# A change to a kernel

A Trainium2 kernel in Tile for eight cores. Each change is traced through the code before it is run; then its result is given, and at the end why.

## The inputs

From the reference program:

~~~python
kernel_name = 'mk_audio_tower_d1_tok_audfeat256_r4_b3420e'
~~~

The reference program's inputs, by name, type and shape, before any split over the cores:

~~~text
x: bfloat16 [64, 256, 128]
L0_tok_filt: bfloat16 [8, 128]
L0_tok_W_k: bfloat16 [1024, 64]
L0_tok_b_k: bfloat16 [64]
L0_attn_x_mix: bfloat16 [6, 64]
L0_attn_W_r: bfloat16 [64, 64]
L0_attn_W_k: bfloat16 [64, 64]
L0_attn_W_v: bfloat16 [64, 64]
L0_attn_W_o: bfloat16 [64, 64]
L0_attn_A_w: bfloat16 [64, 64]
L0_attn_B_w: bfloat16 [64, 64]
L0_attn_b_w: bfloat16 [64]
L0_attn_A_a: bfloat16 [64, 64]
L0_attn_B_a: bfloat16 [64, 64]
L0_attn_b_a: bfloat16 [64]
L0_attn_A_g: bfloat16 [64, 128]
L0_attn_B_g: bfloat16 [128, 64]
L0_attn_k_k: bfloat16 [64]
L0_attn_k_a: bfloat16 [64]
L0_attn_r_k: bfloat16 [64]
L0_attn_gn_w: bfloat16 [64]
L0_attn_gn_b: bfloat16 [64]
L0_ffn_gamma: bfloat16 [64]
L0_ffn_beta: bfloat16 [64]
L0_ffn_Wr: bfloat16 [64, 8]
L0_ffn_br: bfloat16 [8]
L0_ffn_W1: bfloat16 [8, 64, 128]
L0_ffn_b1: bfloat16 [8, 128]
L0_ffn_W2: bfloat16 [8, 128, 64]
L0_ffn_b2: bfloat16 [8, 64]
~~~

## The kernel

This version passes the check below. Parts that the changes do not touch are left out, as marked.

~~~python
import numpy as np
import ml_dtypes
import concourse.bass as bass
from concourse import mybir
F32 = mybir.dt.float32
F16 = mybir.dt.float16
BF16 = mybir.dt.bfloat16
I32 = mybir.dt.int32
U16 = mybir.dt.uint16
ACT = mybir.ActivationFunctionType
OP = mybir.AluOpType
DECAY_SCALE = -0.6065306597126334
KSH = 56.0 * float(np.log(2.0))
NLEV = 7
def _bc(ap, dim, n):
    shape = list(ap.shape)
    shape[dim] = n
    return ap.broadcast_to(shape)
def input_shard_spec():
    return {"x": (("core_a", "core_b", "hbm"), None, None)}
def _consts():
    i = np.arange(128)
    ident = np.eye(128)
# ... lines 24 to 26 left out
    avg2 = np.zeros((128, 2))
# ... lines 28 to 32 left out
    cdup = np.tile(c64, (2, 2))
    idup = np.tile(np.eye(64), (2, 2))
# ... lines 35 to 40 left out
    for n in range(NLEV):
        s = 1 << n
        j = np.array([c for c in range(128) if (c // s) % 2 == 0])
        m = ((i[:, None] // (2 * s)) == (j[None, :] // (2 * s))) & ((i[:, None] // s) % 2 == 1)
        lev.append(m.astype(np.uint16))
    masks = np.concatenate([maskA] + lev, axis=1)
    return pack, masks
def kernel(tc, ins, outs):
    nc = tc.nc
    out = outs[0]
    pack, masks = _consts()
    c_pack = nc.inline_tensor(pack, name="cpack")
    c_id = nc.inline_tensor(np.eye(128).astype(ml_dtypes.bfloat16), name="cid")
    c_mask = nc.inline_tensor(masks, name="cmask")
    c_fill = nc.inline_tensor(np.tile(np.eye(128), (1, 8)).astype(np.float16), name="cfill")
    A = lambda n: ins["L0_attn_" + n]
    Fn = lambda n: ins["L0_ffn_" + n]
    x = ins["x"]
    SHARE = {"he0": ("big", 2), "he1": ("big", 2)}
    for a, b in (("og", "t1"), ("amt", "sgt"), ("r16", "tw"), ("sqo", "sqk"), ("sqh", "sqk"), ("h2s", "asb"), ("yg", "tw"), ("repa", "rep"),
                 ("repo", "rep"), ("reph", "rep"), ("gt6", "gt"), ("gt7", "gt"), ("svb", "gt"), ("sq", "sqk"), ("repk", "sgt")):
        SHARE[a] = (b, 1)
    for j in range(8):
# ... lines 64 to 68 left out
    ) as pp0, tc.psum_pool(name="ps1", bufs=3) as pp1, tc.psum_pool(name="ps2", bufs=2) as pp2:
        pools = [pp0, pp1, pp2]
        def psq(q, shape, dt=F32):
            return pools[q].tile(shape, dt, name=f"ps{q}", tag=f"ps{q}")
        def ctile(shape, dt, name):
            return cp.tile(shape, dt, name=name)
        xtok = [ctile([128, 2, 4, 128], BF16, f"xtok{q}") for q in range(2)]
        def xload(q, eng):
            for hh in range(2):
                eng.dma_start(
                    out=xtok[q][:, hh], in_=x[4 * hh + 2 * q : 4 * hh + 2 * q + 2, :, :].flatten().rearrange("(p f) -> p f", p=128)
                )
        identb = ctile([128, 128], BF16, "identb")
        wk = ctile([128, 8, 64], BF16, "wk")
        filt = ctile([8, 128], BF16, "filt")
        cpk = ctile([128, pack.shape[1]], F16, "cpk")
        NBIG = 7
        ident, cblk, tri, ones128, blkc, cdup, idup = (cpk[:, 128 * k : 128 * k + 128] for k in range(NBIG))
        avg2f = cpk[:, 128 * NBIG : 128 * NBIG + 2]
        d8 = cpk[0:64, 128 * NBIG + 2 : 128 * NBIG + 10]
        wall = ctile([64, 8, 64], BF16, "wall")
        aat = ctile([64, 64], BF16, "aat")
        ba = ctile([64, 64], BF16, "ba")
        bsrc = ctile([64, 5, 64], BF16, "bsrc")
        mk = ctile([128, 512 + 64 * NLEV], U16, "mk")
        xload(0, nc.sync)
        nc.scalar.dma_start(out=identb[:], in_=c_id[:, :])
        nc.scalar.dma_start(out=wk[:], in_=ins["L0_tok_W_k"][:, :].rearrange("(f d) k -> d f k", f=8))
        nc.scalar.dma_start(out=filt[:], in_=ins["L0_tok_filt"][:, :])
        xload(1, nc.sync)
        nc.scalar.dma_start(out=cpk[:], in_=c_pack[:, :])
        nc.sync.dma_start(out=wall[:, 2], in_=A("W_k")[:, :])
        nc.sync.dma_start(out=wall[:, 1], in_=A("A_w")[:, :])
        nc.sync.dma_start(out=wall[:, 3], in_=A("W_v")[:, :])
        nc.sync.dma_start(out=aat[:], in_=A("A_a")[:, :])
        nc.sync.dma_start(out=ba[:], in_=A("B_a")[:, :])
        nc.sync.dma_start(out=wall[:, 0], in_=A("W_r")[:, :])
        nc.sync.dma_start(out=wall[:, 6:8], in_=A("A_g")[:, :].rearrange("k (g m) -> k g m", g=2))
        nc.sync.dma_start(out=bsrc[:, 0], in_=A("B_w")[:, :])
        nc.sync.dma_start(out=bsrc[:, 1:3], in_=A("B_g")[:, :].rearrange("(g k) m -> k g m", g=2))
        nc.sync.dma_start(out=bsrc[:, 3], in_=A("W_o")[:, :])
        nc.sync.dma_start(out=mk[:], in_=c_mask[:, :])
        NA = 9
        vrowa = ctile([NA, 128], BF16, "vrowa")
        vb = lambda ap: _bc(ap.unsqueeze(1), 1, 2)
        mix = A("x_mix")
        nc.gpsimd.dma_start(out=vrowa[0:4, :], in_=vb(mix[0:4, :]))
        nc.gpsimd.dma_start(out=vrowa[4:6, :], in_=vb(mix[3:5, :]))
        nc.gpsimd.dma_start(out=vrowa[6:8, :], in_=vb(_bc(mix[5:6, :], 0, 2)))
        nc.gpsimd.dma_start(out=vrowa[8:9, :], in_=vb(ins["L0_tok_b_k"][:].unsqueeze(0)))
        VN = [A("b_a"), A("k_k"), A("k_a"), A("r_k"), A("gn_w"), A("gn_b"), Fn("gamma"), Fn("beta")]
        NV = len(VN)
        vrow = ctile([NV, 128], BF16, "vrow")
        for k, v in enumerate(VN):
            nc.gpsimd.dma_start(out=vrow[k : k + 1, :], in_=vb(v[:].unsqueeze(0)))
        V_BA, V_KK, V_KA, V_RK, V_GW, V_GB, V_GAM, V_BET = range(NV)
        bwrow = ctile([128, 128], BF16, "bwrow")
        nc.gpsimd.dma_start(out=bwrow[:], in_=_bc(_bc(A("b_w")[:].unsqueeze(0).unsqueeze(1), 0, 128), 1, 2))
        w1 = ctile([128, 8, 128], BF16, "w1")
        w2 = ctile([128, 8, 64], BF16, "w2")
# ... lines 129 to 134 left out
        Asb = [work.tile([128, 4, 8, 128], F16, name=f"Asb{q}", tag=f"big_{q}", bufs=2) for q in range(2)]
        Esb = [[[ctile([128, 4, 128], F16, f"Esb{q}{hh}_{n}") for n in range(NLEV)] for hh in range(2)] for q in range(2)]
        XX = [[ctile([128, 1152], F16, f"XX{q}{hh}") for hh in range(2)] for q in range(2)]
        S0 = [ctile([128, 2, 128], BF16, f"S0{q}") for q in range(2)]
        E2 = [ctile([128, 4, 130], BF16, f"E2{q}") for q in range(2)]
        hs = [ctile([128, 2, 258], F16, f"hs{q}") for q in range(2)]
        hcp = [ctile([128, 512], F16, f"hcp{q}") for q in range(2)]
        xnb = [ctile([128, 512], F16, f"xn{q}") for q in range(2)]
        ygs_ = [ctile([128, 512], F16, f"ygs{q}") for q in range(2)]
        c2 = lambda t: t[:, 0:496].rearrange("p (a b) -> p a b", a=2)
        ysb = [[ctile([128, 4, 64], BF16, f"ysb{q}{hh}") for hh in range(2)] for q in range(2)]
        wbd = ctile([128, 2, 8, 128], F16, "wbd")
        bd = ctile([128, 5, 128], F16, "bd")
        kc = ctile([128, 2], F32, "kc")
        dum = work.tile([128, 512], F16, name="dum", tag="ygb_1", bufs=1)
# ... lines 150 to 154 left out
        for q in range(2):
            nc.vector.memset(hs[q][:, :, 0:1], 0.0)
        act0 = ctile([128, 1], F32, "act0")
        nc.scalar.activation(act0[:], kc[:, 0:1], ACT.Tanh)
        nc.vector.memset(wbd[:], 0.0)
        nc.vector.memset(bd[:], 0.0)
        def fill(q, n):
            for hh in range(2):
                if n < 0:
                    nc.sync.dma_start(out=XX[q][hh][:, 0:1024], in_=c_fill[:, :])
                else:
                    nc.sync.dma_start(out=Esb[q][hh][n][:], in_=c_fill[:, 0:512].rearrange("p (k i) -> p k i", k=4))
        def warm(n):
            wp = psq(2, [128, 512])
            for _ in range(n):
                nc.tensor.matmul(wp[:], lhsT=dum[:, 0:128], rhs=dum[:], start=True, stop=True)
        filtT = ctile([128, 8], BF16, "filtT")
        wc = ctile([128, 8, 64], F16, "wc")
        def xtrans(q):
            tps = []
            for hh in range(2):
                tp = psq(q, [128, 4, 128], BF16)
                for j in range(4):
                    nc.tensor.transpose(tp[:, j], xtok[q][:, hh, j], identb[:])
                tps.append(tp)
            return tps
        def xcopy(q, tps, engs):
            for hh in range(2):
                dst = xT[q][:, hh, 0:512].rearrange("d (p j) -> d j p", j=4)
                (nc.vector.tensor_copy if engs[hh] == "v" else nc.scalar.copy)(dst, tps[hh][:])
        def wtq(q, shape, dt, name):
            tag, n = SHARE.get(name, (name, 1))
            return work.tile(shape, dt, name=f"{name}_{q}", tag=f"{tag}_{q}", bufs=n)
        reps = {}
        def rs_stats(q, sq, nm):
            st = psq(q, [128, 4, 2])
            for c in range(4):
                nc.tensor.matmul(st[:, c], lhsT=sq[:, 128 * c : 128 * c + 128], rhs=avg2[:], start=True, stop=True)
            return st
        def rs_steps(q, st, scale, eps, op, nm, wide=False):
            xx = wtq(q, [128, 8], F32, "nx" + nm)
            yy = wtq(q, [128, 8], F32, "ny" + nm)
            tt = wtq(q, [128, 8], F32, "nt" + nm)
            uu = wtq(q, [128, 8], F32, "nu" + nm)
            rep = wtq(q, [128, 8], F32 if wide else F16, "rp" + nm)
            reps[q, nm] = rep
            V = nc.vector
            return [
                lambda: V.tensor_scalar(xx[:], st[:].rearrange("p a b -> p (a b)"), scale, eps, OP.mult, op),
                lambda: V.tensor_scalar(yy[:].bitcast(I32), xx[:].bitcast(I32), -0.5, 1597463007.0, OP.mult, OP.add),
                lambda: V.tensor_mul(tt[:], yy[:], yy[:]),
                lambda: V.tensor_mul(tt[:], tt[:], xx[:]),
                lambda: V.tensor_scalar(uu[:], tt[:], 0.375, -1.25, OP.mult, OP.add),
                lambda: V.tensor_mul(uu[:], uu[:], tt[:]),
                lambda: V.scalar_tensor_tensor(rep[:], uu[:], 1.875, yy[:], OP.add, OP.mult),
            ]
        def rs_bcast(q, nm, wide=False):
            rep = reps[q, nm]
            bc = psq(q, [128, 512])
            for c in range(4):
                for k in range(2):
                    nc.tensor.matmul(
                        bc[64 * k : 64 * k + 64, 128 * c : 128 * c + 128], lhsT=_bc(rep[:, 2 * c + k : 2 * c + k + 1], 1, 64),
                        rhs=ident32[:] if wide else ident, start=True, stop=True,
                    )
            return bc
        avg2 = ctile([128, 2], BF16, "avg2")
        vec8 = ctile([128, NA], F32, "vec8")
        h_ = [work.tile([128, 512], F16, name=f"h_{q}", tag=f"h_{q}", bufs=1) for q in range(2)]
        aaT = ctile([64, 64], BF16, "aaT")
        vcab = ctile([64, 2, 64], F16, "vcab")
        rm = ctile([64, 2], F32, "rm")
        wm = ctile([64, 2, 8, 64], F16, "wm")
        vec = ctile([128, NV], F32, "vec")
        nkk = ctile([128, 4], F32, "nkk")
        col = lambda k: vec[:, k : k + 1]
        bsf = ctile([64, 5, 64], F16, "bsf")
        rkbd = ctile([128, 128], F16, "rkbd")
        ident32 = ctile([128, 128], F32, "ident32")
        def conv_mm(q, hp, lo, hi):
            for k in range(lo, hi):
                f, hh = divmod(k, 2)
                nc.tensor.matmul(
                    hp[64 * hh : 64 * hh + 64], lhsT=wc[:, f], rhs=xT[q][:, hh, f : f + 512],
                    start=(f == 0), stop=(f == 7),
                )
        def relu(q, hp):
            nc.scalar.activation(h_[q][:], hp[:], ACT.Relu, bias=vec8[:, 8:9])
            nc.gpsimd.tensor_copy(c2(hcp[q]), h_[q][:].rearrange("p (a b) -> p a b", a=2)[:, :, 0:248])
        def center(q):
            hc = psq(q, [128, 512])
            nc.tensor.matmul(hc[:], lhsT=cblk, rhs=h_[q][:], start=True, stop=True)
            sq = wtq(q, [128, 512], BF16, "sq")
            nc.scalar.activation(sq[:], hc[:], ACT.Square)
            return sq
        def hsmul(q, bc):
            nc.vector.tensor_tensor(
                out=hs[q][:, :, 1:257], in0=h_[q][:].rearrange("p (a b) -> p a b", a=2),
                in1=bc[:].rearrange("p (a b) -> p a b", a=2), op=OP.mult,
            )
        def wmul(lo, hi, src):
            nc.vector.tensor_tensor(
                out=wm[:, 1, lo:hi], in0=src, in1=_bc(vec8[0:64, lo:hi].unsqueeze(2), 2, 64), op=OP.mult
            )
            nc.vector.tensor_sub(wm[:, 0, lo:hi], src, wm[:, 1, lo:hi])
        def wprod(d):
            wps = psq(2, [128, 8, 64])
            nc.tensor.matmul(
                wps[:].rearrange("p a b -> p (a b)"), lhsT=cdup[0:64], rhs=wm[:, d].rearrange("p a b -> p (a b)"),
                start=True, stop=True,
            )
            return wps
        def wstore(d, wps):
            nc.scalar.copy(wbd[0:64, d, :, 0:64], wps[0:64])
            nc.scalar.copy(wbd[64:128, d, :, 64:128], wps[64:128])
        P = [{}, {}]
        def proj_q(q, k, pq):
            pr = psq(pq, [128, 2, 256])
            nc.tensor.matmul(pr[:], lhsT=wbd[:, 0, k], rhs=hs[q][:, :, 1:257], start=True, stop=False)
            nc.tensor.matmul(pr[:], lhsT=wbd[:, 1, k], rhs=hs[q][:, :, 0:256], start=False, stop=True)
            return pr[:].rearrange("p a b -> p (a b)")
        def pairs_q(q, m, hh, pq):
            sl = slice(64 * hh, 64 * hh + 64)
            am = psq(pq, [128, 4, 128])
            src = P[q]["bt"] if m < 2 else P[q]["kt"]
            ar = P[q]["ar"]
            for c in range(2):
                for p in range(2):
                    cg = 2 * p + c
                    nc.tensor.matmul(
                        am[:, 2 * c + p], lhsT=src[sl, 128 * cg : 128 * cg + 128], rhs=ar[sl, cg, m % 2],
                        start=True, stop=True,
                    )
            msk = _bc(mk[:, 128 * m : 128 * m + 128].unsqueeze(1), 1, 4)
            if m % 2 == 0:
                nc.vector.copy_predicated(Asb[q][:, m, 4 * hh : 4 * hh + 4], msk, am[:])
                return
            amt = wtq(q, [128, 4, 128], F32, "amt")
            nc.scalar.copy(amt[:], am[:])
            nc.gpsimd.affine_select(
                out=Asb[q][:, m, 4 * hh : 4 * hh + 4], in_=amt[:], pattern=[[0, 4], [1, 128]], compare_op=OP.is_ge,
                fill=0.0, base=0, channel_multiplier=-1,
            )
        v4 = lambda t: t.rearrange("p (a b) -> p a b", a=4)
        def s_w(q):
            pw = proj_q(q, 1, q)
            tw = P[q]["tw"] = wtq(q, [128, 512], F16, "tw")
            nc.scalar.activation(tw[:], pw, ACT.Tanh)
        def s_k(q):
            pk = proj_q(q, 2, q)
            sqk = P[q]["sqk"] = wtq(q, [128, 512], BF16, "sqk")
            nc.scalar.activation(sqk[:], pk, ACT.Square, scale=col(V_KK))
            P[q]["pk"] = pk
        def s_ksb(q):
            ksb = P[q]["ksb"] = wtq(q, [128, 512], F16, "ksb")
            nc.scalar.copy(ksb[:], P[q]["pk"])
        def s_p2(q):
            tw = P[q]["tw"]
            p2 = psq(q, [128, 4, 128])
            for c in range(4):
                nc.tensor.matmul(p2[:, c], lhsT=tw[:, 128 * c : 128 * c + 128], rhs=bd[:, 0], start=True, stop=False)
                nc.tensor.matmul(p2[:, c], lhsT=ones128, rhs=bwrow[:], start=False, stop=True)
            sgt = P[q]["sgt"] = wtq(q, [128, 4, 128], F32, "sgt")
            nc.scalar.activation(sgt[:], p2[:], ACT.Tanh, scale=0.5)
        def s_sg(q):
            sg = P[q]["sg"] = wtq(q, [128, 4, 128], F16, "sg")
            nc.vector.tensor_scalar(sg[:], P[q]["sgt"][:], 0.5, 0.5, OP.mult, OP.add)
            cum = P[q]["cum"] = psq(q, [128, 4, 128])
            for c in range(4):
                nc.tensor.matmul(cum[:, c], lhsT=sg[:, c], rhs=tri, start=True, stop=True)
        def s_exp(q):
            cum = P[q]["cum"]
            E3 = P[q]["E3"] = wtq(q, [128, 512], BF16, "E3")
            nc.scalar.activation(
                E3[:], cum[:].rearrange("p a b -> p (a b)"), ACT.Exp, bias=kc[:, 1:2], scale=-DECAY_SCALE
            )
            nc.scalar.activation(E2[q][:, :, 1:129], cum[:], ACT.Exp, bias=kc[:, 0:1], scale=DECAY_SCALE)
        def s_a(q):
            pa = proj_q(q, 5, q)
            ath = wtq(q, [128, 512], F16, "ath")
            nc.scalar.activation(ath[:], pa, ACT.Tanh, bias=nkk[:, 3:4], scale=0.5)
            asb = P[q]["asb"] = wtq(q, [128, 512], F16, "asb")
            nc.gpsimd.tensor_scalar(asb[:], ath[:], -0.5, -0.5, OP.mult, OP.add)
            t1 = P[q]["t1"] = wtq(q, [128, 512], F16, "t1")
            nc.gpsimd.tensor_scalar(t1[:], ath[:], nkk[:, 2:3], nkk[:, 1:2], OP.mult, OP.add)
        def s_st(q):
            st = rs_stats(q, P[q]["sqk"], "k")
            P[q]["nk"] = rs_steps(q, st, 64.0, 1e-24, OP.max, "k", wide=True)
        def s_nk(q, lo, hi):
            for f in P[q]["nk"][lo:hi]:
                f()
        def s_bck(q):
            P[q]["bck"] = rs_bcast(q, "k", True)
        def s_kf(q):
            kf = P[q]["kf"] = wtq(q, [128, 512], F16, "kf")
            nc.vector.tensor_mul(kf[:], P[q]["ksb"][:], P[q]["t1"][:])
        def s_kkn(q):
            D = P[q]
            kkn = D["kkn"] = wtq(q, [128, 512], F16, "kkn")
            nc.vector.scalar_tensor_tensor(kkn[:], D["ksb"][:], nkk[:, 0:1], D["bck"][:], OP.mult, OP.mult)
            aab = wtq(q, [128, 512], F16, "aab")
            nc.vector.tensor_mul(aab[:], kkn[:], D["asb"][:])
            bt = D["bt"] = wtq(q, [128, 512], BF16, "bt")
            nc.vector.tensor_mul(bt[:], aab[:], D["E3"][:])
            ar = D["ar"] = wtq(q, [128, 4, 2, 128], BF16, "ar")
            nc.vector.tensor_mul(ar[:, :, 0], v4(kkn[:]), E2[q][:, :, 0:128])
        def s_kt(q):
            kt = P[q]["kt"] = wtq(q, [128, 512], BF16, "kt")
            nc.vector.tensor_mul(kt[:], P[q]["kf"][:], P[q]["E3"][:])
        def s_ar1(q):
            D = P[q]
            pr = proj_q(q, 0, 2)
            r16 = wtq(q, [128, 512], F16, "r16")
            nc.scalar.copy(r16[:], pr)
            nc.vector.tensor_mul(D["ar"][:, :, 1], v4(r16[:]), E2[q][:, :, 1:129])
            rk = D["rk"] = wtq(q, [128, 512], F16, "rk")
            nc.gpsimd.tensor_mul(rk[:], r16[:], D["kf"][:])
        for q in range(2):
            nc.gpsimd.memset(Asb[q][:, 0].bitcast(F32), 0.0)
            nc.gpsimd.memset(S0[q][:], 0.0)
            nc.gpsimd.memset(E2[q][:, :, 0:1], 2.0**56)
        ET = mybir.EngineType
        with tc.manual_schedule(engines={ET.PE, ET.Activation, ET.DVE}):
            warm(5)
            tp0 = xtrans(0)
            fps = psq(1, [128, 8], BF16)
            nc.tensor.transpose(fps[:], filt[:], identb[0:8, 0:8])
            nc.vector.tensor_copy(filtT[:], fps[:])
            xcopy(0, tp0, "vs")
            tp1 = xtrans(1)
            nc.vector.tensor_tensor(out=wc[:], in0=wk[:], in1=_bc(filtT[:].unsqueeze(2), 2, 64), op=OP.mult)
            xcopy(1, tp1, "vs")
            warm(4)
            hp0 = psq(0, [128, 512])
            conv_mm(0, hp0, 0, 16)
            vps8 = psq(2, [128, NA], BF16)
            nc.tensor.transpose(vps8[:], vrowa[:], identb[0:NA, 0:NA])
            nc.vector.tensor_copy(vec8[:], vps8[:])
            relu(0, hp0)
            aps = psq(2, [64, 64], BF16)
            nc.tensor.transpose(aps[:], aat[:], identb[0:64, 0:64])
            nc.vector.tensor_copy(aaT[:], aps[:])
            hp1 = psq(1, [128, 512])
            conv_mm(1, hp1, 0, 6)
            nc.vector.tensor_copy(avg2[:], avg2f)
            nc.vector.tensor_copy(ident32[:], ident)
            nc.vector.reduce_sum(rm[:, 0:1], wall[:, 3], axis=mybir.AxisListType.X)
            nc.vector.tensor_scalar(rm[:, 0:1], rm[:, 0:1], -1.0 / 64, None, OP.mult)
            nc.vector.tensor_scalar(vcab[:, 0], wall[:, 3], rm[:, 0:1], None, OP.add)
            wmul(0, 4, wall[:, 0:4])
            sq0 = center(0)
            abps = psq(2, [64, 64])
            nc.tensor.matmul(abps[:], lhsT=aaT[:], rhs=ba[:], start=True, stop=True)
            nc.vector.tensor_copy(vcab[:, 1], abps[:])
            conv_mm(1, hp1, 6, 12)
            st0 = rs_stats(0, sq0, "a")
            stp = rs_steps(0, st0, 1.0, 1e-5, OP.add, "a")
            wmul(6, 8, wall[:, 6:8])
            stp[0]()
            wmul(4, 6, vcab[:])
            vps = psq(2, [128, NV], BF16)
            nc.tensor.transpose(vps[:], vrow[:], identb[0:NV, 0:NV])
            w0 = wprod(0)
            stp[1]()
            nc.vector.tensor_copy(vec[:], vps[:])
            stp[2]()
            w1_ = wprod(1)
            nc.vector.reduce_sum(rm[:, 1:2], bsrc[:, 3], axis=mybir.AxisListType.X)
            stp[3]()
            nc.vector.tensor_scalar(rm[:, 1:2], rm[:, 1:2], -1.0 / 64, None, OP.mult)
            stp[4]()
            nc.vector.tensor_copy(bsf[:, 0:4], bsrc[:, 0:4])
            stp[5]()
            nc.vector.tensor_scalar(bsf[:, 4], bsrc[:, 3], rm[:, 1:2], None, OP.add)
            stp[6]()
            conv_mm(1, hp1, 12, 16)
            wstore(0, w0)
            bc0 = rs_bcast(0, "a")
            wstore(1, w1_)
            relu(1, hp1)
            bps_ = psq(2, [128, 5, 64])
            nc.tensor.matmul(
                bps_[:].rearrange("p a b -> p (a b)"), lhsT=idup[0:64], rhs=bsf[:].rearrange("p a b -> p (a b)"),
                start=True, stop=True,
            )
            nc.vector.tensor_scalar(nkk[:, 0:1], col(V_KK), -1.0, None, OP.mult)
            nc.vector.tensor_scalar(nkk[:, 1:2], col(V_KA), -0.5, 1.0, OP.mult, OP.add)
            hsmul(0, bc0)
            s_w(0)
            nc.vector.tensor_scalar(nkk[:, 2:3], col(V_KA), 0.5, None, OP.mult)
            nc.vector.tensor_scalar(nkk[:, 3:4], col(V_BA), 0.5, None, OP.mult)
            nc.vector.tensor_copy(bd[0:64, :, 0:64], bps_[0:64])
            nc.vector.tensor_copy(bd[64:128, :, 64:128], bps_[64:128])
            sq1 = center(1)
            s_k(0)
            s_p2(0)
            st1 = rs_stats(1, sq1, "a")
            stp1 = rs_steps(1, st1, 1.0, 1e-5, OP.add, "a")
            s_ksb(0)
            s_st(0)
            s_a(0)
            for f in stp1[0:3]:
# ... lines 457 to 462 left out
            stp1[5]()
            s_nk(0, 3, 4)
            stp1[6]()
            bc1 = rs_bcast(1, "a")
            s_nk(0, 4, 5)
            s_sg(0)
            s_nk(0, 5, 7)
            s_exp(0)
            hsmul(1, bc1)
            s_w(1)
            s_bck(0)
            s_k(1)
            s_kf(0)
            s_kkn(0)
            s_p2(1)
            s_ksb(1)
            s_st(1)
            s_a(1)
            s_nk(1, 0, 1)
            s_nk(1, 1, 3)
            s_sg(1)
            s_nk(1, 3, 4)
            pairs_q(0, 0, 0, 0)
            s_nk(1, 4, 5)
            pairs_q(0, 0, 1, 0)
            s_nk(1, 5, 7)
            s_exp(1)
            s_bck(1)
            s_kf(1)
            s_kkn(1)
            pairs_q(1, 0, 0, 1)
            pairs_q(1, 0, 1, 1)
        nc.gpsimd.tensor_scalar(rkbd[:], blkc, col(V_RK), 0.0, OP.mult, OP.add)
        for n in range(-1, NLEV):
            for q in range(2):
                fill(q, n)
        for q in range(2):
            for m in (2,):
                nc.gpsimd.memset(Asb[q][:, m].bitcast(F32), 0.0)
        for hh in range(2):
            sl = slice(64 * hh, 64 * hh + 64)
            nc.gpsimd.dma_start(out=w1[sl], in_=Fn("W1")[:, :, :].rearrange("e d h -> d e h"))
            nc.gpsimd.dma_start(out=wr[sl], in_=Fn("Wr")[:, :])
            nc.gpsimd.memset(w1bd[64 - 64 * hh : 128 - 64 * hh, hh], 0.0)
        nc.gpsimd.dma_start(out=w2[:], in_=Fn("W2")[:, :, :].rearrange("e h d -> h e d"))
        nc.gpsimd.dma_start(out=b1r[:], in_=Fn("b1")[:, :])
        nc.gpsimd.dma_start(out=brb[:], in_=_bc(Fn("br")[:].unsqueeze(0), 0, 128))
        nc.gpsimd.dma_start(out=b2r[:], in_=_bc(Fn("b2")[:, :].unsqueeze(0), 0, 8))
        for q in range(2):
            for t in (hcp[q], xnb[q], ygs_[q]):
                nc.gpsimd.memset(t[:, 496:512], 0.0)
        ffn = []
        def ffn_prep():
            for hh in range(2):
                sl = slice(64 * hh, 64 * hh + 64)
                nc.gpsimd.tensor_scalar(w1bd[sl, hh], w1[sl], vec[sl, V_GAM : V_GAM + 1], 0.0, OP.mult, OP.add)
            betb = ctile([128, 1], BF16, "betb")
            nc.vector.tensor_copy(betb[:], col(V_BET))
            bps = psq(2, [128, 8])
            for e in range(8):
                nc.tensor.matmul(bps[:, e : e + 1], lhsT=w1[0:64, e], rhs=betb[0:64], start=True, stop=True)
            b1ps = psq(2, [128, 8], BF16)
            nc.tensor.transpose(b1ps[:], b1r[:], identb[0:8, 0:8])
            b1s = ctile([128, 8], F32, "b1s")
            nc.vector.tensor_copy(b1s[:], b1ps[:])
            b1c = ctile([128, 8], F32, "b1c")
            nc.vector.tensor_tensor(out=b1c[:], in0=bps[:], in1=b1s[:], op=OP.add)
            betf = ctile([64, 128], BF16, "betf")
            nc.vector.tensor_copy(betf[:], _bc(betb[0:64], 1, 128))
            rps = psq(2, [128, 8])
            nc.tensor.matmul(rps[:], lhsT=betf[:], rhs=wr[0:64], start=True, stop=True)
            brc = ctile([128, 8], F32, "brc")
            nc.vector.tensor_tensor(out=brc[:], in0=rps[:], in1=brb[:], op=OP.add)
            wrbd = ctile([128, 2, 8], F16, "wrbd")
            nc.gpsimd.memset(wrbd[:], 0.0)
            for hh in range(2):
                sl = slice(64 * hh, 64 * hh + 64)
                nc.gpsimd.tensor_scalar(wrbd[sl, hh], wr[sl], vec[sl, V_GAM : V_GAM + 1], 0.0, OP.mult, OP.add)
            b2p = ctile([64, 8, 64], F16, "b2p")
            nc.gpsimd.tensor_tensor(
                out=b2p[:], in0=_bc(b2r[:].unsqueeze(1), 1, 8), in1=_bc(d8.unsqueeze(2), 2, 64), op=OP.mult
            )
            ffn.append((b1c, brc, wrbd, b2p))
        def stream(q):
            def ps(shape, dt=F32):
                return psq(q, shape, dt)
            def wt(shape, dt, name):
                tag, n = SHARE.get(name, (name, 1))
                return work.tile(shape, dt, name=f"{name}_{q}", tag=f"{tag}_{q}", bufs=n)
            def rsqrt_bc(sq, scale, eps, op, nm, wide=False):
                f = rs_stats(q, sq, nm)
                for step in rs_steps(q, f, scale, eps, op, nm, wide):
                    step()
                return rs_bcast(q, nm, wide)
# ... lines 557 to 559 left out
            def pairs(m, hh, pq):
                pairs_q(q, m, hh, pq)
            side = sidework(q, proj, pairs)
            aux = {}
            def level(n, hh):
                s = 1 << n
                X = XX[q][hh]
# ... lines 567 to 575 left out
                E = Esb[q][hh][n][:].rearrange("p k i -> p (k i)")
# ... lines 577 to 684 left out
            def tok(ap, j):
                return ap.rearrange("k (t j) -> k t j", j=4)[:, :, j]
            NT = 128
            heb = {}
            ypb = {}
            def z1(hh, es):
                if hh not in heb:
                    heb[hh] = wt([128, 8, 512], BF16, f"he{hh}")
                sl = slice(64 * hh, 64 * hh + 64)
                for e in es:
                    zp = ps([128, 512])
                    nc.tensor.matmul(zp[:], lhsT=w1bd[:, hh, e], rhs=xnf, start=True, stop=True)
                    nc.scalar.activation(heb[hh][:, e], zp[:], ACT.Gelu, bias=b1c[:, e : e + 1])
# ... lines 698 to 771 left out
            for j in range(4):
                z2(0, j)
                yield
            zq = [psq((0, 0, 0, 2)[j], [NT, 8, 64]) for j in range(4)]
            def zexp(e):
                for j in range(4):
                    nc.tensor.matmul(
                        zq[j][:, e], lhsT=tok(heb[1][:, e], j), rhs=w2[:, e], start=True, stop=True
                    )
# ... lines 781 to 786 left out
            ym = lambda j, lhsT, rhs: nc.tensor.matmul(
                yq[:, j], lhsT=lhsT, rhs=rhs, start=False, stop=True, skip_group_check=True
            )
            for e in range(4):
                zexp(e)
            zsq = [wt([NT, 8, 64], F16, f"zq{j}") for j in range(4)]
            def zmul(j, lo, hi):
                nc.vector.tensor_tensor(
                    out=zsq[j][:, lo:hi], in0=zq[j][:, lo:hi], in1=_bc(wf[:, 4 + j, lo:hi].unsqueeze(2), 2, 64),
                    op=OP.mult,
                )
            for e in range(4, 8):
                z1(1, (e,))
                j = e - 4
                ym(j, tok(hcf, j), ident[:, sl])
                ym(j, tok(ygf, j), bd[:, 3, sl])
                yield
            for j in range(4):
# ... lines 805 to 807 left out
            for j in range(4):
                for e in range(4):
                    ym(j, ident[0:NT, 0:NT], zsq[j][:, e])
            for j in range(4):
                zmul(j, 4, 8)
                for e in range(4, 8):
                    ym(j, ident[0:NT, 0:NT], zsq[j][:, e])
            nc.vector.tensor_copy(ysb[q][1][0:NT], yq[:])
            yield
        def sidework(q, proj_, pairs):
            def ps(shape, dt=F32):
                return psq(2, shape, dt)
            def wt(shape, dt, name):
                tag, n = SHARE.get(name, (name, 1))
                return work.tile(shape, dt, name=f"{name}_{q}", tag=f"{tag}_{q}", bufs=n)
            def proj(k):
                return proj_(k, 2)
            s_kt(q)
            bt, kt = P[q]["bt"], P[q]["kt"]
            pvt = ps([128, 4, 128])
            for c in range(4):
                p, cc = divmod(c, 2)
                o = 128 * cc
                nc.tensor.matmul(pvt[:, c], lhsT=hs[q][:, p, 1 + o : 129 + o], rhs=wbd[:, 0, 4], start=True, stop=False)
                nc.tensor.matmul(pvt[:, c], lhsT=hs[q][:, p, o : 128 + o], rhs=wbd[:, 1, 4], start=False, stop=True)
            Vt = wt([128, 4, 128], F16, "Vt")
            nc.scalar.copy(Vt[:], pvt[:])
            yield {"Vt": Vt}
            pairs(2, 0, 2)
            yield {}
            pairs(2, 1, 2)
            yield {}
            tb = ps([128, 4, 128], BF16)
            for p in range(2):
                o = 256 * p
                nc.tensor.transpose(tb[:, 2 * p], bt[:, o : o + 128], identb[:])
                nc.tensor.transpose(tb[:, 2 * p + 1], kt[:, o : o + 128], identb[:])
            bk = wt([128, 4, 128], BF16, "bk")
            nc.scalar.copy(bk[:], tb[:])
            yield {"bk": bk}
            rp = ps([128, 4, 64])
# ... lines 849 to 854 left out
            rsb = wt([128, 4, 64], F16, "rsb0")
            nc.scalar.copy(rsb[:], rp[:])
            s_ar1(q)
            rk = P[q]["rk"]
# ... lines 859 to 868 left out
            for k in (6, 7):
# ... lines 870 to 872 left out
                gs = wt([128, 512], F16, f"gs{k}")
                nc.gpsimd.tensor_scalar(gs[:], gt[:], 0.5, 0.5, OP.mult, OP.add)
                gl.append(gs)
                yield {}
            gp = ps([128, 512])
            nc.tensor.matmul(gp[:], lhsT=bd[:, 1], rhs=gl[0][:], start=True, stop=False)
            nc.tensor.matmul(gp[:], lhsT=bd[:, 2], rhs=gl[1][:], start=False, stop=True)
            gsb = wt([128, 512], F16, "gsb")
            nc.scalar.copy(gsb[:], gp[:])
            ggw = wt([128, 512], F16, "ggw")
            nc.gpsimd.tensor_scalar(ggw[:], gsb[:], col(V_GW), 0.0, OP.mult, OP.add)
            yield {"ggw": ggw}
            pv = proj(3)
            vsb = wt([128, 512], F16, "vsb")
            nc.scalar.copy(vsb[:], pv)
            yield {}
            sps = ps([128, 512])
# ... lines 890 to 892 left out
            svb = wt([128, 512], F16, "svb")
            nc.gpsimd.tensor_scalar(svb[:], sv[:], 1.0, col(V_GB), OP.mult, OP.add)
            ygb = wt([128, 512], F16, "ygb")
            nc.gpsimd.tensor_mul(ygb[:], svb[:], gsb[:])
            yield {"ygb": ygb}
        live = [stream(0), stream(1)]
        def run(q, n):
            for _ in range(n):
                if next(live[q], None) is not None:
                    pass
        run(0,4)
        ffn_prep()
        run(0,7)
        run(1,11)
        run(0,100)
        run(1,100)
        every = [[ctile([128, 8, 256], BF16, f"every{q}{hh}") for hh in range(2)] for q in range(2)]
        ov = out[:, :, :].rearrange("(r g s) t c -> g r (s t c)", r=8, g=4).rearrange("g r (p f) -> g p r f", p=124)
        order = [(0, 0), (0, 1), (1, 0), (1, 1)]
        with tc.collective(
            replica_groups=[list(range(8))], shared_outs=[every[q][hh][:] for q, hh in order], sems=4
# ... lines 914 to 921 left out
        for k, (q, hh) in enumerate(order):
            eng = (nc.sync, nc.scalar)[k % 2]
            eng.dma_start(out=ov[2 * hh + q], in_=every[q][hh][0:124])
~~~

## The check

Each version is built for the chip and then run in the instruction-level simulator with its race detector on. The run must end, and the outputs must be finite and agree with the reference within bounds. A version can fail by a data race, a semaphore race, a deadlock, NaN or inf, wrong values, a read of memory that it has not written, or a refusal by the build. The simulator fills memory that was never written with NaN and refuses most reads of bytes that still belong to an earlier tile. Tile gives a tile its slot at its first write; tiles of one tag take their slots in the order in which the code first writes them, while other ready work may be reordered; a deadlock over slots is found when the kernel is built. The race detector takes semaphore waits and drains, with what follows from them, as order. Queue order serves between TensorE's matmuls and transposes, except in the row-tile case below; on another engine it does not order a compute instruction's write after an earlier compute instruction's read, whatever the distance. It also counts as data races, when nothing orders them, two engines on one PSUM bank and 32-partition quadrant, reads included; two matmuls from different row tiles of one tiling mode into one bank and quadrant; and two Pool instructions in which different Q7 cores both read or both write the same 16 partitions, the cores being counted from each operand's start partition. A wait on an engine's compute instruction covers its earlier compute instructions. Most reads of SBUF or PSUM bytes last written under another tensor's name are refused, padding included.

## Change 1, to the kernel above

~~~diff
--- before.py
+++ after.py
@@ -93,27 +93,27 @@
         mk = ctile([128, 512 + 64 * NLEV], U16, "mk")
         xload(0, nc.sync)
         nc.scalar.dma_start(out=identb[:], in_=c_id[:, :])
+        nc.scalar.dma_start(out=filt[:], in_=ins["L0_tok_filt"][:, :])
         nc.scalar.dma_start(out=wk[:], in_=ins["L0_tok_W_k"][:, :].rearrange("(f d) k -> d f k", f=8))
-        nc.scalar.dma_start(out=filt[:], in_=ins["L0_tok_filt"][:, :])
         xload(1, nc.sync)
-        nc.scalar.dma_start(out=cpk[:], in_=c_pack[:, :])
-        nc.sync.dma_start(out=wall[:, 2], in_=A("W_k")[:, :])
-        nc.sync.dma_start(out=wall[:, 1], in_=A("A_w")[:, :])
-        nc.sync.dma_start(out=wall[:, 3], in_=A("W_v")[:, :])
+        nc.sync.dma_start(out=cpk[:], in_=c_pack[:, :])
         nc.sync.dma_start(out=aat[:], in_=A("A_a")[:, :])
         nc.sync.dma_start(out=ba[:], in_=A("B_a")[:, :])
+        nc.sync.dma_start(out=wall[:, 1], in_=A("A_w")[:, :])
+        nc.sync.dma_start(out=wall[:, 2], in_=A("W_k")[:, :])
         nc.sync.dma_start(out=wall[:, 0], in_=A("W_r")[:, :])
+        nc.sync.dma_start(out=wall[:, 3], in_=A("W_v")[:, :])
+        nc.sync.dma_start(out=bsrc[:, 0], in_=A("B_w")[:, :])
+        nc.sync.dma_start(out=mk[:], in_=c_mask[:, :])
         nc.sync.dma_start(out=wall[:, 6:8], in_=A("A_g")[:, :].rearrange("k (g m) -> k g m", g=2))
-        nc.sync.dma_start(out=bsrc[:, 0], in_=A("B_w")[:, :])
         nc.sync.dma_start(out=bsrc[:, 1:3], in_=A("B_g")[:, :].rearrange("(g k) m -> k g m", g=2))
         nc.sync.dma_start(out=bsrc[:, 3], in_=A("W_o")[:, :])
-        nc.sync.dma_start(out=mk[:], in_=c_mask[:, :])
         NA = 9
         vrowa = ctile([NA, 128], BF16, "vrowa")
         vb = lambda ap: _bc(ap.unsqueeze(1), 1, 2)
         mix = A("x_mix")
-        nc.gpsimd.dma_start(out=vrowa[0:4, :], in_=vb(mix[0:4, :]))
-        nc.gpsimd.dma_start(out=vrowa[4:6, :], in_=vb(mix[3:5, :]))
+        nc.gpsimd.dma_start(out=vrowa[0:5, :], in_=vb(mix[0:5, :]))
+        nc.gpsimd.dma_start(out=vrowa[5:6, :], in_=vb(mix[3:4, :]))
         nc.gpsimd.dma_start(out=vrowa[6:8, :], in_=vb(_bc(mix[5:6, :], 0, 2)))
         nc.gpsimd.dma_start(out=vrowa[8:9, :], in_=vb(ins["L0_tok_b_k"][:].unsqueeze(0)))
         VN = [A("b_a"), A("k_k"), A("k_a"), A("r_k"), A("gn_w"), A("gn_b"), Fn("gamma"), Fn("beta")]
@@ -189,7 +189,7 @@
         def rs_stats(q, sq, nm):
             st = psq(q, [128, 4, 2])
             for c in range(4):
-                nc.tensor.matmul(st[:, c], lhsT=sq[:, 128 * c : 128 * c + 128], rhs=avg2[:], start=True, stop=True)
+                nc.tensor.matmul(st[:, c], lhsT=sq[:, 128 * c : 128 * c + 128], rhs=avg2f, start=True, stop=True)
             return st
         def rs_steps(q, st, scale, eps, op, nm, wide=False):
             xx = wtq(q, [128, 8], F32, "nx" + nm)
@@ -218,7 +218,6 @@
                         rhs=ident32[:] if wide else ident, start=True, stop=True,
                     )
             return bc
-        avg2 = ctile([128, 2], BF16, "avg2")
         vec8 = ctile([128, NA], F32, "vec8")
         h_ = [work.tile([128, 512], F16, name=f"h_{q}", tag=f"h_{q}", bufs=1) for q in range(2)]
         aaT = ctile([64, 64], BF16, "aaT")
@@ -228,7 +227,7 @@
         vec = ctile([128, NV], F32, "vec")
         nkk = ctile([128, 4], F32, "nkk")
         col = lambda k: vec[:, k : k + 1]
-        bsf = ctile([64, 5, 64], F16, "bsf")
+        bsf = ctile([64, 4, 64], F16, "bsf")
         rkbd = ctile([128, 128], F16, "rkbd")
         ident32 = ctile([128, 128], F32, "ident32")
         def conv_mm(q, hp, lo, hi):
@@ -257,16 +256,16 @@
                 out=wm[:, 1, lo:hi], in0=src, in1=_bc(vec8[0:64, lo:hi].unsqueeze(2), 2, 64), op=OP.mult
             )
             nc.vector.tensor_sub(wm[:, 0, lo:hi], src, wm[:, 1, lo:hi])
-        def wprod(d):
-            wps = psq(2, [128, 8, 64])
+        def wprod(d, lo, hi):
+            wps = psq(2, [128, hi - lo, 64])
             nc.tensor.matmul(
-                wps[:].rearrange("p a b -> p (a b)"), lhsT=cdup[0:64], rhs=wm[:, d].rearrange("p a b -> p (a b)"),
-                start=True, stop=True,
+                wps[:].rearrange("p a b -> p (a b)"), lhsT=cdup[0:64],
+                rhs=wm[:, d, lo:hi].rearrange("p a b -> p (a b)"), start=True, stop=True,
             )
             return wps
-        def wstore(d, wps):
-            nc.scalar.copy(wbd[0:64, d, :, 0:64], wps[0:64])
-            nc.scalar.copy(wbd[64:128, d, :, 64:128], wps[64:128])
+        def wstore(d, lo, hi, wps):
+            nc.scalar.copy(wbd[0:64, d, lo:hi, 0:64], wps[0:64])
+            nc.scalar.copy(wbd[64:128, d, lo:hi, 64:128], wps[64:128])
         P = [{}, {}]
         def proj_q(q, k, pq):
             pr = psq(pq, [128, 2, 256])
@@ -330,7 +329,7 @@
             )
             nc.scalar.activation(E2[q][:, :, 1:129], cum[:], ACT.Exp, bias=kc[:, 0:1], scale=DECAY_SCALE)
         def s_a(q):
-            pa = proj_q(q, 5, q)
+            pa = proj_q(q, 4, q)
             ath = wtq(q, [128, 512], F16, "ath")
             nc.scalar.activation(ath[:], pa, ACT.Tanh, bias=nkk[:, 3:4], scale=0.5)
             asb = P[q]["asb"] = wtq(q, [128, 512], F16, "asb")
@@ -377,74 +376,58 @@
         with tc.manual_schedule(engines={ET.PE, ET.Activation, ET.DVE}):
             warm(5)
             tp0 = xtrans(0)
+            xcopy(0, tp0, "vs")
+            warm(2)
             fps = psq(1, [128, 8], BF16)
             nc.tensor.transpose(fps[:], filt[:], identb[0:8, 0:8])
             nc.vector.tensor_copy(filtT[:], fps[:])
-            xcopy(0, tp0, "vs")
+            nc.vector.tensor_tensor(out=wc[:], in0=wk[:], in1=_bc(filtT[:].unsqueeze(2), 2, 64), op=OP.mult)
             tp1 = xtrans(1)
-            nc.vector.tensor_tensor(out=wc[:], in0=wk[:], in1=_bc(filtT[:].unsqueeze(2), 2, 64), op=OP.mult)
             xcopy(1, tp1, "vs")
-            warm(4)
             hp0 = psq(0, [128, 512])
             conv_mm(0, hp0, 0, 16)
+            relu(0, hp0)
+            hp1 = psq(1, [128, 512])
+            conv_mm(1, hp1, 0, 2)
+            aps = psq(2, [64, 64], BF16)
+            nc.tensor.transpose(aps[:], aat[:], identb[0:64, 0:64])
+            nc.vector.tensor_copy(aaT[:], aps[:])
             vps8 = psq(2, [128, NA], BF16)
             nc.tensor.transpose(vps8[:], vrowa[:], identb[0:NA, 0:NA])
             nc.vector.tensor_copy(vec8[:], vps8[:])
-            relu(0, hp0)
-            aps = psq(2, [64, 64], BF16)
-            nc.tensor.transpose(aps[:], aat[:], identb[0:64, 0:64])
-            nc.vector.tensor_copy(aaT[:], aps[:])
-            hp1 = psq(1, [128, 512])
-            conv_mm(1, hp1, 0, 6)
-            nc.vector.tensor_copy(avg2[:], avg2f)
-            nc.vector.tensor_copy(ident32[:], ident)
-            nc.vector.reduce_sum(rm[:, 0:1], wall[:, 3], axis=mybir.AxisListType.X)
-            nc.vector.tensor_scalar(rm[:, 0:1], rm[:, 0:1], -1.0 / 64, None, OP.mult)
-            nc.vector.tensor_scalar(vcab[:, 0], wall[:, 3], rm[:, 0:1], None, OP.add)
-            wmul(0, 4, wall[:, 0:4])
-            sq0 = center(0)
+            conv_mm(1, hp1, 2, 6)
             abps = psq(2, [64, 64])
             nc.tensor.matmul(abps[:], lhsT=aaT[:], rhs=ba[:], start=True, stop=True)
             nc.vector.tensor_copy(vcab[:, 1], abps[:])
-            conv_mm(1, hp1, 6, 12)
+            sq0 = center(0)
+            wmul(0, 4, wall[:, 0:4])
+            conv_mm(1, hp1, 6, 10)
             st0 = rs_stats(0, sq0, "a")
             stp = rs_steps(0, st0, 1.0, 1e-5, OP.add, "a")
-            wmul(6, 8, wall[:, 6:8])
-            stp[0]()
-            wmul(4, 6, vcab[:])
+            wmul(4, 5, vcab[:, 1:2])
+            w0 = wprod(0, 0, 5)
+            w1_ = wprod(1, 0, 5)
+            for f in stp:
+                f()
+            conv_mm(1, hp1, 10, 16)
+            wstore(0, 0, 5, w0)
+            bc0 = rs_bcast(0, "a")
+            hsmul(0, bc0)
+            wstore(1, 0, 5, w1_)
+            relu(1, hp1)
+            bps_ = psq(2, [128, 64])
+            nc.tensor.matmul(bps_[:], lhsT=idup[0:64], rhs=bsrc[:, 0], start=True, stop=True)
+            nc.vector.tensor_copy(bd[0:64, 0, 0:64], bps_[0:64])
+            nc.vector.tensor_copy(bd[64:128, 0, 64:128], bps_[64:128])
             vps = psq(2, [128, NV], BF16)
             nc.tensor.transpose(vps[:], vrow[:], identb[0:NV, 0:NV])
-            w0 = wprod(0)
-            stp[1]()
             nc.vector.tensor_copy(vec[:], vps[:])
-            stp[2]()
-            w1_ = wprod(1)
-            nc.vector.reduce_sum(rm[:, 1:2], bsrc[:, 3], axis=mybir.AxisListType.X)
-            stp[3]()
-            nc.vector.tensor_scalar(rm[:, 1:2], rm[:, 1:2], -1.0 / 64, None, OP.mult)
-            stp[4]()
-            nc.vector.tensor_copy(bsf[:, 0:4], bsrc[:, 0:4])
-            stp[5]()
-            nc.vector.tensor_scalar(bsf[:, 4], bsrc[:, 3], rm[:, 1:2], None, OP.add)
-            stp[6]()
-            conv_mm(1, hp1, 12, 16)
-            wstore(0, w0)
-            bc0 = rs_bcast(0, "a")
-            wstore(1, w1_)
-            relu(1, hp1)
-            bps_ = psq(2, [128, 5, 64])
-            nc.tensor.matmul(
-                bps_[:].rearrange("p a b -> p (a b)"), lhsT=idup[0:64], rhs=bsf[:].rearrange("p a b -> p (a b)"),
-                start=True, stop=True,
-            )
             nc.vector.tensor_scalar(nkk[:, 0:1], col(V_KK), -1.0, None, OP.mult)
             nc.vector.tensor_scalar(nkk[:, 1:2], col(V_KA), -0.5, 1.0, OP.mult, OP.add)
-            hsmul(0, bc0)
-            s_w(0)
             nc.vector.tensor_scalar(nkk[:, 2:3], col(V_KA), 0.5, None, OP.mult)
             nc.vector.tensor_scalar(nkk[:, 3:4], col(V_BA), 0.5, None, OP.mult)
-            nc.vector.tensor_copy(bd[0:64, :, 0:64], bps_[0:64])
-            nc.vector.tensor_copy(bd[64:128, :, 64:128], bps_[64:128])
+            s_w(0)
+            nc.vector.tensor_copy(ident32[:], ident)
             sq1 = center(1)
             s_k(0)
             s_p2(0)
@@ -469,12 +452,21 @@
             s_nk(0, 5, 7)
             s_exp(0)
             hsmul(1, bc1)
+            nc.vector.reduce_sum(rm[:, 0:1], wall[:, 3], axis=mybir.AxisListType.X)
+            nc.vector.tensor_scalar(rm[:, 0:1], rm[:, 0:1], -1.0 / 64, None, OP.mult)
+            nc.vector.tensor_scalar(vcab[:, 0], wall[:, 3], rm[:, 0:1], None, OP.add)
+            wmul(5, 6, vcab[:, 0:1])
+            wmul(6, 8, wall[:, 6:8])
             s_w(1)
             s_bck(0)
             s_k(1)
+            w0 = wprod(0, 5, 8)
+            w1_ = wprod(1, 5, 8)
             s_kf(0)
             s_kkn(0)
             s_p2(1)
+            wstore(0, 5, 8, w0)
+            wstore(1, 5, 8, w1_)
             s_ksb(1)
             s_st(1)
             s_a(1)
@@ -493,6 +485,18 @@
             pairs_q(1, 0, 0, 1)
             pairs_q(1, 0, 1, 1)
         nc.gpsimd.tensor_scalar(rkbd[:], blkc, col(V_RK), 0.0, OP.mult, OP.add)
+        def gprep():
+            nc.vector.reduce_sum(rm[:, 1:2], bsrc[:, 3], axis=mybir.AxisListType.X)
+            nc.vector.tensor_scalar(rm[:, 1:2], rm[:, 1:2], -1.0 / 64, None, OP.mult)
+            nc.vector.tensor_copy(bsf[:, 0:3], bsrc[:, 1:4])
+            nc.vector.tensor_scalar(bsf[:, 3], bsrc[:, 3], rm[:, 1:2], None, OP.add)
+            bps4 = psq(2, [128, 4, 64])
+            nc.tensor.matmul(
+                bps4[:].rearrange("p a b -> p (a b)"), lhsT=idup[0:64], rhs=bsf[:].rearrange("p a b -> p (a b)"),
+                start=True, stop=True,
+            )
+            nc.vector.tensor_copy(bd[0:64, 1:5, 0:64], bps4[0:64])
+            nc.scalar.copy(bd[64:128, 1:5, 64:128], bps4[64:128])
         for n in range(-1, NLEV):
             for q in range(2):
                 fill(q, n)
@@ -828,8 +832,8 @@
             for c in range(4):
                 p, cc = divmod(c, 2)
                 o = 128 * cc
-                nc.tensor.matmul(pvt[:, c], lhsT=hs[q][:, p, 1 + o : 129 + o], rhs=wbd[:, 0, 4], start=True, stop=False)
-                nc.tensor.matmul(pvt[:, c], lhsT=hs[q][:, p, o : 128 + o], rhs=wbd[:, 1, 4], start=False, stop=True)
+                nc.tensor.matmul(pvt[:, c], lhsT=hs[q][:, p, 1 + o : 129 + o], rhs=wbd[:, 0, 5], start=True, stop=False)
+                nc.tensor.matmul(pvt[:, c], lhsT=hs[q][:, p, o : 128 + o], rhs=wbd[:, 1, 5], start=False, stop=True)
             Vt = wt([128, 4, 128], F16, "Vt")
             nc.scalar.copy(Vt[:], pvt[:])
             yield {"Vt": Vt}
@@ -901,6 +905,7 @@
                 if next(live[q], None) is not None:
                     pass
         run(0,4)
+        gprep()
         ffn_prep()
         run(0,7)
         run(1,11)
~~~

### Trace

1. Hunk by hunk.
 - Loads: `filt` before `wk`; `cpk` from the scalar to the sync queue; `wall`, `bsrc`, `mk` reordered. `vrowa` rows 4 and 5 swap meaning.
 - `rs_stats`: rhs is `avg2f` (F16) and the tile `avg2` goes.
 - `bsf` shrinks from 5 to 4 slots.
 - `wprod`/`wstore`: range lo:hi, PSUM tile `[128, hi - lo, 64]`.
 - `s_a`: slot 5 becomes 4. `pvt` in sidework: slot 4 becomes 5.
 - Manual block head: `relu(0, hp0)`, `aps`, `vps8`, `fps`, `warm`, `abps`, `bps_`, `vps`, `ident32` reordered; `wbd` slots 0 to 4 first; `bd` slot 0 alone.
 - Manual block, later: centred W_v, `wmul(5, 6)`, `wmul(6, 8)`, then `wprod`/`wstore` for 5 to 8.
 - New `gprep()`: `rm` column 1, `bsf`, a ps2 tile `bps4`, `bd[:, 1:5]`; called after `run(0,4)`.

2. Loads. Does any byte lose its writer? `wall` slots 0, 1, 2, 3, 6:8 are still each loaded; slots 4 and 5 are not loaded in either version and not read, as `wmul` takes them from `vcab`. `bsrc` 0, 1:3 and 3 remain. `vrowa[0:5]`, `[5:6]`, `[6:8]`, `[8:9]` cover all 9 rows, so the transpose of `vrowa[:]` reads written bytes.

3. Do the mix rows still match? Row 4 is now mix[4] and row 5 is mix[3]. `wmul(4, 5, vcab[:, 1:2])` pairs the A_a·B_a product with mix[4]; `wmul(5, 6, vcab[:, 0:1])` pairs centred W_v with mix[3]. `s_a` reads slot 4 and `pvt` slot 5. Consistent on the printed lines.

4. `rs_stats` operands: lhsT `sq` is BF16 and rhs `avg2f` is F16. The unchanged `lhsT=ones128, rhs=bwrow[:]` has the same pairing, F16 with BF16, in a version that builds, so neither operand is 4-byte and the pairing is known to be accepted. `cpk` is loaded whole before, so the columns are written. Any other use of `avg2` in a left-out line cannot be seen.

5. `wprod` shapes: 5 · 64 · 4 = 1280 bytes and 3 · 64 · 4 = 768 bytes, each within one 2 KiB bank. `wstore(0, 0, 5, w0)` writes `wbd[0:64, 0, 0:5, 0:64]` from `[64, 5, 64]`; shapes agree. `wprod(0, 0, 5)` needs `wm[:, 0, 0:5]`, written by `wmul(0, 4, ...)` and `wmul(4, 5, ...)`, both earlier.

6. Manual head in order. PE: warm, `tp0`, warm, `fps`, `tp1`, `conv_mm(0, hp0, 0, 16)`. `wc` is produced before by the vector multiply from `filtT`, and `xT[0]` by `xcopy(0, ...)`. Next comes
 `relu(0, hp0)`
 whose body is `nc.scalar.activation(h_[q][:], hp[:], ACT.Relu, bias=vec8[:, 8:9])`. Question: who wrote `vec8` column 8 by now? The tile is `vec8 = ctile([128, NA], F32, "vec8")`, with no initial value. Its only printed writer is `nc.vector.tensor_copy(vec8[:], vps8[:])`. In the old order that line stood directly above `relu(0, hp0)`. In the new order these come between relu and the writer: `hp1`, `conv_mm(1, hp1, 0, 2)`, `aps` with its copy, and the `vps8` transpose. The writer follows the reader in code order.

7. Could something else order the copy first? Dependencies are drawn from the order in which the code traces accesses: relu's read comes first, so the later copy becomes a write after a read and waits for relu, not the reverse. It is this dependency that keeps relu from being moved behind the copy: `tc.manual_schedule` fixes the order of the Activation and DVE engines only within each engine. The Trainium skill says ACTIVATE computes `func(scale * in + bias)` with a per-partition pointer bias, so column 8 really is fetched. The left-out lines before the block (150 to 154) cannot write `vec8`: the name is only made further down, after `avg2`'s old line. Lines between its creation and the block are printed and none writes it; the gpsimd memsets touch `Asb`, `S0` and `E2`. This suspicion does not close: relu(0) reads bytes never written under this name. Since a tile gets its slot at its first write, the read even precedes the tile's having a slot.

8. Does `relu(1, hp1)` share the fault? It stands after the copy, so no. `wmul` reads `vec8[0:64, lo:hi]` after the copy as well.

9. PSUM slots, ps2 with two: warm, warm, `aps`, `vps8`, `abps`, `w0`, `w1_`, `bps_`, `vps`. `bps_` waits for `w0`, freed by `wstore(0, 0, 5, w0)` on Activation, which of the ps2 tiles reads only `w0`. `vps` waits for `w1_`, freed by `wstore(1, ...)`. `w0` for 5 to 8 waits for `bps_`, freed by the two `bd` copies. No cycle in these.

10. `ident32` is copied after `s_w(0)`; its first reader is `s_bck(0)`, later. `vec` is copied before `nkk`, and `nkk` before `s_a(0)`. `bd[:, 0]` is written before `s_p2(0)`; its off-diagonal zeros come from `nc.vector.memset(bd[:], 0.0)`.

11. `gprep`: `bsf[:, 0:3]` takes `bsrc` 1 to 3 and `bsf[:, 3]` the centred W_o, so `bd` 1 to 4 hold what they held. `bps4` is 1024 bytes. Printed readers of `bd[:, 1]`, `bd[:, 2]` and `bd[:, 3]` lie late in sidework and stream. How far `run(0,4)` drives sidework rests on left-out lines of stream, so a read of the zeroed slots cannot be excluded there, nor asserted.

12. Weighing. The read in step 6 is certain on every schedule and is met in the first microseconds, before any possible fault of step 11. It could surface as NaN through the Relu bias or as a slot trouble at build, but its nature is a read of a tile before its first write. Forecast: the version fails by reading `vec8` unwritten in `relu(0, hp0)`.

Verdict before the run: it reads memory that it has not written, or goes out of bounds (chance of passing: 3 in 100).

### Result

The version read memory that it had not written, or went out of bounds.

~~~text
concourse.bass_interp.WorkerFailure: Worker process crashed during simulation: 1 (exit code 1), 2 (exit code 1), 3 (exit code 1), 4 (exit code 1), 5 (exit code 1), 6 (exit code 1), 7 (exit code 1), 8 (exit code 1)
Worker 1 raised RuntimeError: Attempt to read data for sbuf tensor vec8_231 (id: 86) accessed memory that's uninitialized
(The other workers' errors are in this exception's `raised`, and on stderr.)
~~~

## Trying a fix

Steps 6 and 7 found it: the message's `vec8_231` is `vec8`, whose column 8 is the bias in `relu(0, hp0)`. The repair must trace the `vps8` copy first; moving only the relu keeps the new TensorE order. Step 8 clears the other readers.

~~~diff
--- before.py
+++ after.py
@@ -387,5 +387,4 @@
             hp0 = psq(0, [128, 512])
             conv_mm(0, hp0, 0, 16)
-            relu(0, hp0)
             hp1 = psq(1, [128, 512])
             conv_mm(1, hp1, 0, 2)
@@ -396,4 +395,5 @@
             nc.tensor.transpose(vps8[:], vrowa[:], identb[0:NA, 0:NA])
             nc.vector.tensor_copy(vec8[:], vps8[:])
+            relu(0, hp0)
             conv_mm(1, hp1, 2, 6)
             abps = psq(2, [64, 64])
~~~

The relu now follows the copy that fills all 9 columns of `vec8`, and still precedes `center(0)`, the first reader of `h_[0]`. `hp0` stays open only across tiles of ps1 and ps2, so no slot of ps0 is waited for meanwhile. The remaining risk is `gprep()` after `run(0,4)`: left-out lines of the stream may read `bd` slots 1 to 4 while they are still zero, giving wrong values. That looks unlikely, as the gates come late. Chance of passing: 87 in 100.

The patched version passed the check.

The run confirms that tracing the `vec8` copy first cures the fault; the patched version was not run on a chip. It gives up the place of `relu(0, hp0)` ahead of the `aps` copy. Moving the three `vps8` lines above the relu would also mend it. The forecast errs in "the first reader of `h_[0]`": relu's own `nc.gpsimd.tensor_copy` reads it earlier. Its view of `gprep()` was a guess at left-out lines.

## Why change 1 failed

The deciding rule is the one in step 7: Tile draws a dependency from the order in which accesses are traced, so a read traced before the first write of its tile waits for no writer. It rests on the message and on the order of the code. Before the change, the three `vps8` lines directly above `relu(0, hp0)` protected the bias.

A chip would be harmed too (not run there): the Trainium skill's ScalarE page has the bias added to every element before the function, so `h_[0]` would be built from whatever SBUF held instead of `L0_tok_b_k`.

The trace in hindsight. The forecast was right. Steps 6 and 7 decided it.

Step 9 is incomplete: its list "warm, warm, `aps`, `vps8`, `abps`, `w0`, `w1_`, `bps_`, `vps`" stops at `vps`. The step goes on to the second `w0`, but leaves out the second `w1_`, made by `wprod(1, 5, 8)`, and `bps4`. So "No cycle in these" covers only part of ps2. The patched version keeps those allocations, and its pass settles the rest of the slots, at the build.

Steps 4 and 11 left open what rests on left-out lines (other uses of `avg2`, the reach of `run(0,4)`). The pass of the patched version, which keeps both changes, settles them in the simulator.

To carry over. When a change reorders calls to helpers in a traced Tile block, open each helper and check that the bytes of every tile it reads, bias operands included, are written by code traced before that read, above the call or earlier in the helper itself.
